# A change to a kernel

A Trainium2 kernel in Tile for eight cores. Each change is traced through the code before it is run; then its result is given, and at the end why.

## The inputs

From the reference program:

~~~python
kernel_name = 'mk_hybrid_d1_jaxref_r8_36182b'
~~~

The reference program's inputs, by name, type and shape, before any split over the cores:

~~~text
L0_attn_a_x: bfloat16 [2, 2048, 128]
L0_attn_a_Wq: bfloat16 [128, 128]
L0_attn_a_bq: bfloat16 [128]
L0_attn_a_Wk: bfloat16 [128, 128]
L0_attn_a_bk: bfloat16 [128]
L0_attn_a_Wv: bfloat16 [128, 128]
L0_attn_a_bv: bfloat16 [128]
L0_attn_a_Wo: bfloat16 [128, 128]
L0_attn_a_bo: bfloat16 [128]
L0_attn_b_W_up: bfloat16 [128, 128]
L0_attn_b_W_v: bfloat16 [128, 128]
L0_attn_b_W_proj: bfloat16 [128, 128]
L0_attn_b_identity: bfloat16 [128]
L0_attn_b_W_scan_raw: bfloat16 [128, 128]
L0_ffn_Wg: bfloat16 [128, 16]
L0_ffn_w1: bfloat16 [16, 128, 512]
L0_ffn_w2: bfloat16 [16, 512, 128]
~~~

## The kernel

This version passes the check below. Parts that the changes do not touch are left out, as marked.

~~~python
import numpy as np
import concourse.bass as bass
import concourse.tile as tile
from concourse import mybir
F32 = mybir.dt.float32
F16 = mybir.dt.float16
BF16 = mybir.dt.bfloat16
ALU = mybir.AluOpType
ACTF = mybir.ActivationFunctionType
AX = mybir.AxisListType
P = 128
CAP = 80
NE = 16
NS = NE * CAP
SAFE = 70.0
SEED = 1
GROUP = [list(range(8))]
PAD = 64
H = 64
def input_shard_spec():
    return {"L0_attn_a_x": ("core_a", None, None)}
def _polar_coeffs(l, n):
    out, u = [], 1.0
    for _ in range(n):
        if l / u >= 1 - 5e-6:
            c = ((15 / 8) / u, (-10 / 8) / u**3, (3 / 8) / u**5)
        else:
            q, r = (3 * l + u) / 4, (l + 3 * u) / 4
            for _ in range(100):
                A = np.array([[l, l**3, l**5, 1], [q, q**3, q**5, -1], [r, r**3, r**5, 1], [u, u**3, u**5, -1]])
# ... lines 31 to 33 left out
            c = (a, b, cc)
        out.append(tuple(float(v) for v in c))
        l = c[0] * l + c[1] * l**3 + c[2] * l**5
        u = 2 - l
    return out
def kernel(tc, ins, outs):
    K(tc, ins, outs).run()
class Order:
    LAT = {("DVE", "DVE"): 0.127, ("DVE", "PE"): 0.149, ("DVE", "ACT"): 0.128, ("DVE", "POOL"): 0.155,
# ... lines 43 to 45 left out
    MODE = 0.1085
    def __init__(self):
        self.ops, self.stream, self.kind = [], 0, 0
    def add(self, eng, dur, fn, deps, lock=None, unlock=None, mode=None, load=0.0, bank=None):
        self.ops.append((eng, dur, fn, sorted(set(deps)), lock, unlock, (self.stream, self.kind), mode, load, bank))
        self.kind += 1
        return len(self.ops) - 1
    def plan(self, users, holds, prio, look):
        ops, n, LAT = self.ops, len(self.ops), self.LAT
        left = [len(o[3]) for o in ops]
        ready, avail = {i for i in range(n) if not left[i]}, [0.0] * n
        free, held, lock_free, order, last, now, uses = {}, {}, {}, [], 0.0, None, {}
        while ready:
            best = None
            for i in ready:
                eng, dur, fn, deps, lock, unlock, _, mode, load, bank = ops[i]
                t = free.get(eng, 0.0)
                if mode is not None and mode != now:
                    t += self.MODE
                if avail[i] > t:
# ... lines 66 to 78 left out
            ready.discard(i)
            order.append(i)
            e = free[eng] = t + dur
            last = max(last, e)
            if mode is not None:
                now = mode
            if bank:
                for x in bank[1]:
                    w = ("w" if bank[0] == "r" else "r", x)
                    uses[w] = max(uses.get(w, 0.0), e + LAT[eng, "PE" if bank[0] == "r" else "DVE"])
            if lock:
                held[lock] = holds[i]
# ... lines 91 to 93 left out
            for u in users[i]:
                a = e + LAT[eng, ops[u][0]] + (ops[u][8] if eng != "PE" else 0.0)
                if a > avail[u]:
                    avail[u] = a
# ... lines 98 to 100 left out
        assert len(order) == n
        return last, order
    def emit(self, order):
        ops, n = self.ops, len(self.ops)
        if order is None:
            users, holds, tail = [[] for _ in ops], {}, [o[1] for o in ops]
            for i, o in enumerate(ops):
                for d in o[3]:
                    users[d].append(i)
                    if o[5] and ops[d][4] == o[5]:
                        holds[d] = holds.get(d, 0) + 1
# ... lines 112 to 114 left out
            rng, best = np.random.default_rng(SEED), None
            kinds = sorted({o[6] for o in ops})
            for k in range(2500):
                look = (0.01, 0.03, 0.06, 0.1, 0.2)[k % 5]
                if k < 25:
                    bias = {q: -2.0 * (k // 5) * (q[0] == 1) for q in kinds}
                else:
                    bias = {q: best[2][q] + rng.standard_normal() * (0.2 + 0.6 * (k % 3)) * (rng.random() < 0.2) for q in kinds}
                    look = best[3] if k % 3 else look
                p = self.plan(users, holds, [tail[i] + bias[ops[i][6]] for i in range(n)], look) + (bias, look)
                if best is None or p[0] < best[0]:
# ... lines 126 to 130 left out
class K:
    def __init__(self, tc, ins, outs):
        self.tc, self.nc, self.out = tc, tc.nc, outs[0]
        self.safe, self.order = False, None
        self.i = {k.replace("L0_", ""): v for k, v in ins.items()}
    def const(self, arr, name, dt, eng=None):
        nc = self.nc
        t = self.cp.tile(list(arr.shape), dt, name=name)
        np_dt = {F32: np.float32, F16: np.float16, BF16: mybir.dt.np(BF16) if hasattr(mybir.dt, "np") else None}[dt]
        if dt == BF16:
            import ml_dtypes
            np_dt = ml_dtypes.bfloat16
        d = nc.inline_tensor(np.ascontiguousarray(arr.astype(np_dt)), name="c_" + name)
        (eng or nc.sync).dma_start(out=t[:], in_=d[:])
        return t
    def core_const(self, arr, name, dt, idx):
        import ml_dtypes
        nc = self.nc
        t = self.cp.tile(list(arr.shape[1:]), dt, name=name)
        np_dt = {F32: np.float32, F16: np.float16, BF16: ml_dtypes.bfloat16}[dt]
        a2 = np.ascontiguousarray(arr.astype(np_dt).reshape(arr.shape[0], P, -1))
        d = nc.inline_tensor(a2, name="c_" + name)
        o = t[:]
        if len(t.shape) > 2:
            o = o.rearrange({3: "p a b -> p (a b)", 4: "p a b c -> p (a b c)"}[len(t.shape)])
        nc.sync.dma_start(out=o.unsqueeze(1) if False else o, in_=d[bass.ds(idx, 1), :, :].rearrange("o p f -> p (o f)"))
        return t
    def run(self):
# ... lines 159 to 178 left out
    def setup(self):
# ... lines 180 to 182 left out
        self.epsc = pp.tile([P, 1], F32, name="epsc")
        nc.vector.memset(self.epsc[:], 1e-5)
        self.xo = pp.tile([P, 4, P], BF16, name="xo")
        self.xall = pp.tile([P, 16, P], BF16, name="xall")
        self.wnat = pp.tile([P, 8, P], BF16, name="wnat")
        self.bqk = pp.tile([P, 2], BF16, name="bqk")
        self.bvo = pp.tile([P, 2, P], BF16, name="bvo")
# ... lines 190 to 219 left out
        self.st = [pp.tile([P, 4, PAD + P], F16, name="st%d" % k) for k in range(10)]
        self.at = [pp.tile([H, 4, 32], F16, name="at%d" % k) for k in range(2)]
        self.zeros = pp.tile([P, 512], F16, name="zeros")
        self.onec = pp.tile([P, 1], F16, name="onec")
        self.abad = pp.tile([P, 1], F16, name="abad")
        self.cnt = pp.tile([1, 3], mybir.dt.int32, name="cnt")
        self.wgc = pp.tile([P, NE], F32, name="wgc")
        self.boc = pp.tile([P, 1], F32, name="boc")
        self.bob = pp.tile([P, 1], BF16, name="bob")
        nc.sync.dma_start(out=self.bob[:], in_=i["attn_a_bo"][:].rearrange("(p o) -> p o", o=1))
        self.xT = pp.tile([P, 512], F32, name="xT")
        self.x1 = pp.tile([P, 4, P], F32, name="x1")
        self.x2 = pp.tile([P, 4, P], F32, name="x2")
        self.x3 = pp.tile([P, 4, P], F32, name="x3")
        self.x4 = pp.tile([P, 4, P], BF16, name="x4")
    def setup_late(self):
        nc, tc, i = self.nc, self.tc, self.i
        cp, pp = self.cp, self.pp
        wgb = self.wgb = pp.tile([P, NE], BF16, name="wgb")
        nc.sync.dma_start(out=wgb[:], in_=i["ffn_Wg"][:, :])
        self.wg = pp.tile([P, NE], F32, name="wg")
# ... lines 241 to 243 left out
        L = np.triu(np.ones((P, P)), 1)
# ... lines 245 to 279 left out
        def shift(s):
            G, H = np.zeros((P, P)), np.zeros((P, P))
            for gg_ in range(4):
                for dd in range(32):
                    src = gg_ - s
                    if src >= 0:
                        G[32 * src + dd, 32 * gg_ + dd] = 1
                    else:
                        H[32 * (src + 4) + dd, 32 * gg_ + dd] = 1
            return G, H
        self.sh = self.const(np.stack(shift(1) + shift(2), 1), "sh", F16)
        G, H = shift(1)
        sc = np.zeros((4, P, 6, P))
        for jj in range(4):
            for k in range(1, 4):
                sc[jj, :, 2 * k - 2] = eye if jj >= k else G
                sc[jj, :, 2 * k - 1] = 0 if jj >= k else H
        self.shc = self.core_const(sc, "shc", F16, self.j)
        fx = np.ones((4, P, 1)); fx[:2, :32] = 0
        self.fix = self.core_const(fx, "fix", F32, self.j)
        idn = self.idn = pp.tile([P, 4], BF16, name="idn")
        for gg_ in range(4):
            nc.sync.dma_start(out=idn[32 * gg_:32 * gg_ + 32, :], in_=i["attn_b_identity"][:].rearrange("(l d) -> d l", d=32))
        self.ident = pp.tile([P, 4], F16, name="ident")
        self.w1 = pp.tile([P, NE, 512], BF16, name="w1")
        self.w2 = pp.tile([P, NE, 4, P], BF16, name="w2")
# ... lines 306 to 308 left out
    def late_casts(self):
        nc = self.nc
        nc.vector.tensor_copy(out=self.wg[:], in_=self.wgb[:])
        nc.vector.tensor_copy(out=self.ident[:], in_=self.idn[:])
        nc.vector.tensor_copy(out=self.boc[:], in_=self.bob[:])
        nc.gpsimd.memset(self.zeros[:], 0.0)
        nc.gpsimd.memset(self.onec[:], 1.0)
        nc.gpsimd.memset(self.abad[:], 0.0)
        for s in self.st:
            nc.gpsimd.tensor_copy(out=s[:, :, 0:PAD], in_=self.ident[:].unsqueeze(2).to_broadcast([P, 4, PAD]))
        for a in self.at:
            nc.gpsimd.memset(a[:], 0.0)
    def ln(self, pool, x, n, tag, outs):
        nc = self.nc
        st = pool.tile([P, n, 6], F32, name="st_" + tag)
        mv = pool.tile([P, n, 2], F32, name="mv_" + tag)
        rs = pool.tile([P, n], F32, name="rs_" + tag)
# ... lines 326 to 334 left out
    def attention(self):
        nc, tc = self.nc, self.tc
        with tc.sbuf_pool(name="att", bufs=1) as ap, tc.sbuf_pool(name="attp", bufs=6) as ppool:
            self._attention(ap, ppool)
    def _attention(self, ap, ppool):
        nc, tc, pp = self.nc, self.tc, self.pp
        xno = ap.tile([P, 4, P], F16, name="xno")
        xn = ap.tile([P, 16, P], F16, name="xn")
        wT = pp.tile([P, 8, P], BF16, name="wT")
        xnT = ap.tile([P, 16, P], F16, name="xnT")
        xnoT = ap.tile([P, 4, P], F16, name="xnoT")
        kT = ap.tile([P, 2048], F16, name="kT")
        qT = ap.tile([P, 512], F16, name="qT")
        qx = ap.tile([P, 8, 512], F16, name="qx")
        va = ap.tile([P, 16, 16, 10], BF16, name="va")
        att = ap.tile([P, 4, P], F16, name="att")
        attT = ap.tile([P, 4, P], F16, name="attT")
        bqs = ap.tile([P, 2], F32, name="bqs")
        xb = ap.tile([P, 4, P], F32, name="xbo")
        xbT = ap.tile([P, 512], F32, name="xbT")
        self.wT = wT
        nc.gpsimd.memset(va[:, :, :, 8:9], 1.0)
        nc.vector.tensor_copy(out=bqs[:], in_=self.bqk[:])
        with tc.psum_pool(name="psx", bufs=1) as pS, tc.psum_pool(name="psm", bufs=2) as pM:
            po = [pS.tile([P, 512], F32, name="po%d" % b) for b in range(2)]
            for b in range(2):
                nc.vector.memset(po[b][:], 0.0)
            psv = [pS.tile([P, 2, 512], F32, name="S%d" % b) for b in range(2)]
            def wtrans(n, eng):
                ps = pM.tile([P, 512], BF16, name="ptw", tag="m")
                nc.tensor.transpose(ps[:, 0:P], self.wnat[:, n, :], self.idb[:])
                eng(out=wT[:, n, :], in_=ps[:, 0:P])
            act_copy = lambda out, in_: nc.scalar.copy(out, in_)
            wtrans(0, act_copy)
            wtrans(1, act_copy)
            self.ln(ap, self.xo, 4, "xo", [xno])
            ps = pM.tile([P, 512], F16, name="pto", tag="m")
            for g in range(4):
                nc.tensor.transpose(ps[:, g * P:(g + 1) * P], xno[:, g, :], self.idh[:])
            nc.scalar.copy(xnoT[:].rearrange("p g t -> p (g t)"), ps[:])
            nc.vector.tensor_scalar(bqs[:, 0:1], self.bqk[:, 0:1], float(8 ** -0.5), None, ALU.mult)
            nc.vector.tensor_copy(out=bqs[:, 1:2], in_=self.bqk[:, 1:2])
            pq = pM.tile([P, 512], F32, name="pq", tag="m")
            nc.tensor.matmul(pq[:], wT[:, 0, :], xnoT[:].rearrange("p g t -> p (g t)"), start=True, stop=True)
            nc.scalar.activation(qT[:], pq[:], ACTF.Identity, bias=bqs[:, 0:1], scale=float(8 ** -0.5))
            wtrans(2, act_copy)
            def chunk_ln(k0, k1):
                self.ln(ap, self.xall[:, k0:k1, :], k1 - k0, "xa%d" % k0, [xn[:, k0:k1, :]])
            def chunk_pe(k0, k1):
                ps = pM.tile([P, 512], F16, name="pta", tag="m")
                for k in range(k0, k1):
                    nc.tensor.transpose(ps[:, (k - k0) * P:(k - k0 + 1) * P], xn[:, k, :], self.idh[:])
                o, i_ = xnT[:, k0:k1, :].rearrange("p g t -> p (g t)"), ps[:, 0:(k1 - k0) * P]
                if k0 == 0:
                    nc.scalar.copy(o, i_)
                else:
                    nc.vector.tensor_copy(out=o, in_=i_)
            def chunk_kv(k0, k1):
                for _ in chunk_kv2(k0, k1):
                    pass
            def chunk_kv2(k0, k1):
                n = k1 - k0
                pk = pM.tile([P, 512], F32, name="pk", tag="m")
                nc.tensor.matmul(pk[:, 0:n * P], wT[:, 1, :], xnT[:, k0:k1, :].rearrange("p g t -> p (g t)"), start=True, stop=True)
                if k0 == 0:
                    nc.scalar.activation(kT[:, k0 * P:k1 * P], pk[:, 0:n * P], ACTF.Identity, bias=bqs[:, 1:2])
                else:
                    nc.vector.tensor_scalar(kT[:, k0 * P:k1 * P], pk[:, 0:n * P], bqs[:, 1:2], None, ALU.add)
                yield 0.6
                pv = pM.tile([P, 4, P], F32, name="pv", tag="m")
                for k in range(n):
                    nc.tensor.matmul(pv[:, k, :], xnT[:, k0 + k, :], wT[:, 2, :], start=True, stop=True)
                nc.vector.tensor_tensor(va[:, k0:k1, :, 0:8], pv[:, 0:n].rearrange("p k (h d) -> p k h d", d=8),
                                        self.bvo[:, 0, :].rearrange("p (h d) -> p h d", d=8).unsqueeze(1).to_broadcast([P, n, 16, 8]), ALU.add)
            chunk_ln(0, 1)
            chunk_pe(0, 1)
            qmask = lambda s: nc.vector.tensor_scalar(qx[:, s, :], qT[:], self.hmask[:, s:s + 1], None, ALU.mult)
            for s in range(2):
                qmask(s)
            chunk_kv(0, 1)
            for s in range(2, 4):
                qmask(s)
            chunk_ln(1, 4)
            self.setup_late()
            steps = []
            for us in ((0, 1), (2,), (3,)):
                for kb in range(16):
                    for u in us:
                        for ss in ([[2 * u], [2 * u + 1]] if kb < 8 else [[2 * u, 2 * u + 1]]):
                            steps.append((u, kb, ss))
            ns = len(steps)
            pts = {}
            def emit_S(i):
                u, kb, ss = steps[i]
                S, n = psv[i % 2], P - 8 * kb
                for si, s in enumerate(ss):
                    for b in range(2):
                        rhs = qx[64 * b:64 * b + 64, s, :].rearrange("p (g t) -> p g t", g=4)[:, :, 8 * kb:]
                        nc.tensor.matmul(S[:, b, 4 * n * si:4 * n * (si + 1)].rearrange("p (g t) -> p g t", g=4),
                                         kT[64 * b:64 * b + 64, kb * P:(kb + 1) * P], rhs, start=True, stop=True,
                                         tile_position=(64 * b, 0))
            def emit_exp(i):
                u, kb, ss = steps[i]
                S, n, nh = psv[i % 2], P - 8 * kb, 2 * len(ss)
                pt = ppool.tile([P, 1024], BF16, name="pt", tag="pt")
                ptv = pt[:, 0:nh * 4 * n]
                nc.scalar.activation(ptv.rearrange("p (b f) -> p b f", b=2), S[:, :, 0:4 * n * len(ss)], ACTF.Exp)
                band = ptv.rearrange("p (h g t) -> p h g t", h=nh, g=4)[:, :, :, 0:8]
                nc.vector.tensor_tensor(band, band, self.mask[:].unsqueeze(1).to_broadcast([P, nh, 4, 8]), ALU.mult)
                v = ptv.rearrange("p (h g t) -> p h g t", h=nh, g=4)
                for b in range(2):
                    for si, s in enumerate(ss):
                        pts.setdefault((u, kb), {})[2 * b + s - 2 * u] = v[:, b * len(ss) + si]
            def emit_PV(u, kb, heads):
                for c in (0, 2, 1, 3) if len(heads) < 4 else range(4):
                    if c not in heads:
                        continue
                    nc.tensor.matmul(po[u % 2][32 * c:32 * c + 9, :].rearrange("p (g t) -> p g t", g=4)[:, :, 8 * kb:],
                                     va[:, kb, 8 * (c // 2) + 2 * u + c % 2, 0:9], heads[c],
                                     start=(kb == 0), stop=(kb == 15), tile_position=(0, 32 * c), skip_group_check=True)
            def norm(u):
                raw = ppool.tile([P, 512], F32, name="raw", tag="raw", bufs=2)
                nc.vector.tensor_copy(out=raw[:], in_=po[u % 2][:])
                yield 1.0
                for g0 in (0, 2):
                    pb = pM.tile([P, 512], F32, name="pb", tag="m")
                    for g in (0, 1):
                        nc.tensor.transpose(pb[:, g * P:(g + 1) * P], raw[:, (g0 + g) * P:(g0 + g + 1) * P], self.idf[:])
                    pbv = pb[:, 0:2 * P].rearrange("p (g c d) -> p g c d", g=2, c=4)
                    rc = ppool.tile([P, 2, 4], F32, name="rc", tag="rc", bufs=2)
                    nc.vector.reciprocal(rc[:], pbv[:, :, :, 8])
                    for b in range(2):
                        nc.vector.tensor_tensor(att[:, g0:g0 + 2, 64 * b + 16 * u:64 * b + 16 * u + 16].rearrange("p g (i d) -> p g i d", i=2),
                                                pbv[:, :, 2 * b:2 * b + 2, 0:8],
                                                rc[:, :, 2 * b:2 * b + 2].unsqueeze(3).to_broadcast([P, 2, 2, 8]), ALU.mult)
                    yield 1.0
            def side():
                cks = ((1, 4), (4, 8), (8, 12), (12, 16))
                for q, ck in enumerate(cks):
                    chunk_pe(*ck)
                    yield (0.5 if q == 0 else 1.0)
                    for d in chunk_kv2(*ck):
                        yield d
                    if q < 3:
                        chunk_ln(*cks[q + 1])
                    yield (2.0 if q == 0 else 5.0)
                self.late_casts()
                for s in range(4, 8):
                    qmask(s)
                for n in (3, 4, 5, 6):
                    wtrans(n, nc.vector.tensor_copy)
                    yield 3.0
                yield 1.0
                ones = ap.tile([P, P], F32, name="wones")
                nc.gpsimd.memset(ones[:], -1.0 / P)
                yield 1.0
                ps = pM.tile([P, 512], F32, name="pwg", tag="m")
                nc.tensor.matmul(ps[:, 0:NE], ones[:], self.wg[:], start=True, stop=True)
                nc.vector.tensor_tensor(self.wgc[:], self.wg[:], ps[:, 0:NE], ALU.add)
                yield 2.0
                ps = pM.tile([P, 512], BF16, name="pxo", tag="m")
                for g in range(4):
                    nc.tensor.transpose(ps[:, g * P:(g + 1) * P], self.xo[:, g, :], self.idb[:])
                nc.vector.tensor_scalar(xbT[:], ps[:], self.boc[:], None, ALU.add)
                nc.gpsimd.tensor_tensor(xb[:], self.xo[:], self.bvo[:, 1, :].unsqueeze(1).to_broadcast([P, 4, P]), ALU.add)
                yield 2.0
                nrm = ap.tile([16, 6], F32, name="nrm")
                for k in range(5):
                    sq = ppool.tile([P, 512], BF16, name="sq", tag="sq", bufs=2)
                    a = qT[:] if k == 4 else kT[:, 512 * k:512 * k + 512]
                    nc.gpsimd.tensor_tensor(sq[:], a, a, ALU.mult)
                    yield 2.0
                    ps = pM.tile([P, 512], F32, name="pnr", tag="m")
                    nc.tensor.matmul(ps[0:16, :], self.hsum[:], sq[:], start=True, stop=True)
                    nc.vector.tensor_reduce(nrm[:, k:k + 1], ps[0:16, :], AX.X, ALU.max)
                    yield 2.0
                nc.vector.tensor_reduce(nrm[:, 5:6], nrm[:, 0:4], AX.X, ALU.max)
                nc.vector.tensor_scalar(nrm[:, 5:6], nrm[:, 5:6], nrm[:, 4:5], SAFE * SAFE, ALU.mult, ALU.is_lt)
                nc.vector.tensor_scalar(self.abad[0:16, :], nrm[:, 5:6], -1000.0, 1000.0, ALU.mult, ALU.add)
                yield
            gens, now = [[0.0, side()], [4.0, self.polar(ap, pM)]], 0.0
            emit_S(0)
            emit_S(1)
            ready = []
            def flush():
                while ready:
                    u, kb = ready.pop(0)
                    emit_PV(u, kb, pts.pop((u, kb)))
                    if kb == 15:
                        gens.append([now, norm(u)])
            for i in range(ns):
                emit_exp(i)
                if i + 2 < ns:
                    emit_S(i + 2)
                flush()
                u, kb, ss = steps[i]
                if len(pts[(u, kb)]) == 4:
                    ready.append((u, kb))
                now += 0.05 + len(ss) * 8 * (P - 8 * kb) * 0.00084
                for gen in list(gens):
                    if gen[0] <= now:
                        d = next(gen[1], self)
                        if d is self:
                            gens.remove(gen)
                        else:
                            gen[0] = max(gen[0] + (d or 1.6), now)
            flush()
            for gen in gens:
                for _ in gen[1]:
                    pass
            ps = pM.tile([P, 512], F16, name="pat", tag="m")
            for g in range(4):
                nc.tensor.transpose(ps[:, g * P:(g + 1) * P], att[:, g, :], self.idh[:])
            nc.scalar.copy(attT[:].rearrange("p g t -> p (g t)"), ps[:])
            pt = pM.tile([P, 512], F32, name="pxT", tag="m")
            nc.tensor.matmul(pt[:], wT[:, 3, :], attT[:].rearrange("p g t -> p (g t)"), start=True, stop=True)
            nc.vector.tensor_tensor(self.xT[:], pt[:], xbT[:], ALU.add)
            px = pM.tile([P, 4, P], F32, name="px", tag="m")
            for g in range(4):
                nc.tensor.matmul(px[:, g, :], attT[:, g, :], wT[:, 3, :], start=True, stop=True)
            nc.vector.tensor_tensor(self.x1[:], xb[:], px[:], ALU.add)
    def safe_attention(self):
        with self.tc.sbuf_pool(name="sat", bufs=1) as ap, self.tc.sbuf_pool(name="satp", bufs=2) as sp, self.tc.psum_pool(name="sap", bufs=1) as pS, \
                self.tc.psum_pool(name="sam", bufs=2) as pM:
            self._safe_attention(ap, sp, pS, pM)
    def _safe_attention(self, ap, sp, pS, pM):
        nc, wT = self.nc, self.wT
        t = lambda nm, dt, *sh: ap.tile([P] + list(sh), dt, name="s_" + nm)
        xno, xnoT, xn, xnT = t("xno", F16, 4, P), t("xnoT", F16, 512), t("xn", F16, 4, P), t("xnT", F16, 4, P)
        kT, qT, qx = t("kT", F16, 2048), t("qT", F16, 512), t("qx", F16, 8, 512)
        va, att, attT = t("va", BF16, 16, 16, 10), t("att", F16, 4, P), t("attT", F16, 512)
        bqs, tpos, key, bias = t("bqs", F32, 2), t("tpos", F32, 4), t("key", F16, 2048), t("bias", F32, 2048)
        def tr(dst, src, ident, dt):
            ps = pM.tile([P, 512], dt, name="s_tr", tag="m")
            for g in range(4):
                nc.tensor.transpose(ps[:, g * P:(g + 1) * P], src[:, g, :], ident[:])
            nc.vector.tensor_copy(out=dst, in_=ps[:])
        tp = np.stack([16 * np.arange(P)[:, None] + 4 * np.arange(4)[None, :] + j for j in range(4)])
        d = nc.inline_tensor(np.ascontiguousarray(tp.astype(np.float32)), name="c_tpos")
        nc.sync.dma_start(out=tpos[:], in_=d[bass.ds(self.j, 1), :, :].rearrange("o p f -> p (o f)"))
        d = nc.inline_tensor(np.ascontiguousarray(np.broadcast_to(np.arange(2048).astype(np.float16), (P, 2048))), name="c_key")
        nc.sync.dma_start(out=key[:], in_=d[:])
        nc.gpsimd.memset(va[:, :, :, 8:9], 1.0)
        nc.vector.tensor_scalar(bqs[:, 0:1], self.bqk[:, 0:1], float(8 ** -0.5), None, ALU.mult)
        nc.vector.tensor_copy(out=bqs[:, 1:2], in_=self.bqk[:, 1:2])
        self.ln(ap, self.xo, 4, "sxo", [xno])
        tr(xnoT[:], xno, self.idh, F16)
        pq = pM.tile([P, 512], F32, name="s_pq", tag="m")
        nc.tensor.matmul(pq[:], wT[:, 0, :], xnoT[:], start=True, stop=True)
        nc.scalar.activation(qT[:], pq[:], ACTF.Identity, bias=bqs[:, 0:1], scale=float(8 ** -0.5))
        for s in range(8):
            nc.vector.tensor_scalar(qx[:, s, :], qT[:], self.hmask[:, s:s + 1], None, ALU.mult)
        for c in range(4):
            self.ln(ap, self.xall[:, 4 * c:4 * c + 4, :], 4, "sx%d" % c, [xn])
            tr(xnT[:].rearrange("p g t -> p (g t)"), xn, self.idh, F16)
            pk = pM.tile([P, 512], F32, name="s_pk", tag="m")
            nc.tensor.matmul(pk[:], wT[:, 1, :], xnT[:].rearrange("p g t -> p (g t)"), start=True, stop=True)
            nc.vector.tensor_scalar(kT[:, 512 * c:512 * c + 512], pk[:], bqs[:, 1:2], None, ALU.add)
            pv = pM.tile([P, 4, P], F32, name="s_pv", tag="m")
            for k in range(4):
                nc.tensor.matmul(pv[:, k, :], xnT[:, k, :], wT[:, 2, :], start=True, stop=True)
            nc.vector.tensor_tensor(va[:, 4 * c:4 * c + 4, :, 0:8], pv[:].rearrange("p k (h d) -> p k h d", d=8),
                                    self.bvo[:, 0, :].rearrange("p (h d) -> p h d", d=8).unsqueeze(1).to_broadcast([P, 4, 16, 8]), ALU.add)
        for g in range(4):
            nc.vector.tensor_scalar(bias[:], key[:], tpos[:, g:g + 1], -1e30, ALU.is_gt, ALU.mult)
            for h in range(16):
                b, s = h // 8, h % 8
                S = pS.tile([P, 2048], F32, name="s_S", tag="S")
                for c in range(4):
                    nc.tensor.matmul(S[:, 512 * c:512 * c + 512], qx[64 * b:64 * b + 64, s, g * P:(g + 1) * P], kT[64 * b:64 * b + 64, 512 * c:512 * c + 512],
                                     start=True, stop=True, tile_position=(64 * b, 0))
                sm = sp.tile([P, 2048], F32, name="s_sm", tag="sm")
                nc.vector.tensor_tensor(sm[:], S[:], bias[:], ALU.add)
                m = sp.tile([P, 1], F32, name="s_m", tag="m")
                nc.vector.tensor_reduce(m[:], sm[:], AX.X, ALU.max)
                nc.vector.tensor_scalar(m[:], m[:], -1.0, None, ALU.mult)
                pe = sp.tile([P, 16, P], BF16, name="s_pe", tag="pe")
                nc.scalar.activation(pe[:].rearrange("p k t -> p (k t)"), sm[:], ACTF.Exp, bias=m[:])
                peT = sp.tile([P, 16, P], BF16, name="s_peT", tag="peT")
                for c in range(4):
                    tr(peT[:, 4 * c:4 * c + 4, :].rearrange("p k t -> p (k t)"), pe[:, 4 * c:4 * c + 4, :], self.idb, BF16)
                o = pM.tile([P, 16], F32, name="s_o", tag="o")
                for k in range(16):
                    nc.tensor.matmul(o[:, 0:9], peT[:, k, :], va[:, k, h, 0:9], start=(k == 0), stop=(k == 15))
                rc = sp.tile([P, 1], F32, name="s_rc", tag="rc")
# ... lines 620 to 622 left out
        px = pM.tile([P, 4, P], F32, name="s_px", tag="m")
# ... lines 624 to 628 left out
    def polar(self, ap, pM):
        nc = self.nc
        co = _polar_coeffs(1e-5, 10)
        aI = ap.tile([P, 10, P], F32, name="paI")
        for it in range(10):
            nc.gpsimd.tensor_scalar(aI[:, it, :], self.idf[:], co[it][0], None, ALU.mult)
        X = ap.tile([P, P], F32, name="pX0")
        nc.vector.tensor_copy(out=X[:], in_=self.wnat[:, 7, :])
        ones = ap.tile([P, P], F32, name="pones")
        nc.gpsimd.memset(ones[:], 1.0)
        ps = pM.tile([P, 512], F32, name="pp", tag="m")
        nc.tensor.matmul(ps[:, 0:P], X[:], X[:], start=True, stop=True)
        sq = ap.tile([P, P], F32, name="psq")
        nrm = ap.tile([P, 1], F32, name="pnrm")
        nc.scalar.activation(sq[:], ps[:, 0:P], ACTF.Square, accum_out=nrm[:])
        yield
        ps = pM.tile([P, 512], F32, name="pp", tag="m")
        nc.tensor.matmul(ps[:, 0:1], ones[:], nrm[:], start=True, stop=True)
        sc = ap.tile([P, 1], F32, name="psc")
        nc.scalar.activation(sc[:], ps[:, 0:1], ACTF.Ln)
        nc.scalar.activation(sc[:], sc[:], ACTF.Exp, scale=-0.25)
        Xs = ap.tile([P, P], F32, name="pXs")
        nc.vector.tensor_scalar(Xs[:], X[:], sc[:], None, ALU.mult)
        yield
        ps = pM.tile([P, 512], F32, name="pp", tag="m")
        nc.tensor.transpose(ps[:, 0:P], Xs[:], self.idf[:])
        XT = ap.tile([P, P], F32, name="pXT0")
        nc.vector.tensor_copy(out=XT[:], in_=ps[:, 0:P])
        yield
        X = Xs
        for it, (a, b, c) in enumerate(co):
            ps = pM.tile([P, 512], F32, name="pp", tag="m")
            nc.tensor.matmul(ps[:, 0:P], X[:], X[:], start=True, stop=True)
            A = ap.tile([P, P], F32, name="pA", tag="pA", bufs=2)
            nc.vector.tensor_copy(out=A[:], in_=ps[:, 0:P])
            bA = ap.tile([P, P], F32, name="pbA", tag="pbA", bufs=2)
            nc.vector.scalar_tensor_tensor(bA[:], A[:], b, aI[:, it, :], ALU.mult, ALU.add)
            yield
            ps = pM.tile([P, 512], F32, name="pp", tag="m")
            nc.tensor.matmul(ps[:, 0:P], A[:], A[:], start=True, stop=True)
            B = ap.tile([P, P], F32, name="pB", tag="pB", bufs=2)
            nc.vector.scalar_tensor_tensor(B[:], ps[:, 0:P], c, bA[:], ALU.mult, ALU.add)
            yield
            ps = pM.tile([P, 512], F32, name="pp", tag="m")
            nc.tensor.matmul(ps[:, 0:P], XT[:], B[:], start=True, stop=True)
            XX = ap.tile([P, 2, P], F32, name="pXX", tag="pXX", bufs=2)
            nc.vector.tensor_copy(out=XX[:, 0, :], in_=ps[:, 0:P])
            if it + 1 < len(co):
                yield 0.8
                ps = pM.tile([P, 512], F32, name="pp", tag="m")
                nc.tensor.matmul(ps[:, 0:P], B[:], XT[:], start=True, stop=True)
                nc.vector.tensor_copy(out=XX[:, 1, :], in_=ps[:, 0:P])
            X, XT = XX[:, 0, :], XX[:, 1, :]
            yield
        Wh = ap.tile([P, P], F16, name="pWh")
        nc.vector.tensor_copy(out=Wh[:], in_=X)
        self.wx = self.pp.tile([P, 4, 2, P], F16, name="wx")
        for l in range(4):
            ps = pM.tile([P, 512], F32, name="pp", tag="m")
# ... lines 688 to 691 left out
    def ffn(self, x, xT, tag, xo):
        with self.tc.sbuf_pool(name=tag, bufs=1) as ap:
            with self.tc.psum_pool(name=tag + "ps", bufs=2) as pM, self.tc.psum_pool(name=tag + "po", bufs=1) as pO, \
                    self.tc.manual_schedule(engines={mybir.EngineType.PE}):
                self._ffn(x, xT, tag, xo, ap, pM, pO)
    def dense(self, x, xo, ap, pM, xn16, oh, gv):
        nc = self.nc
        xnT = ap.tile([P, 512], F16, name="dxnT")
        h = ap.tile([P, 4, 512], F16, name="dh")
        w = ap.tile([P, 4, NE], F32, name="dw")
        acc = ap.tile([P, 4, P], F32, name="dacc")
        nc.vector.tensor_copy(out=acc[:], in_=x[:])
        nc.vector.tensor_tensor(w[:], oh, gv[:].unsqueeze(2).to_broadcast([P, 4, NE]), ALU.mult)
        ps = pM.tile([P, 512], F16, name="dpt", tag="m")
# ... lines 706 to 708 left out
        for e in range(NE):
            for k in range(4):
                ph = pM.tile([P, 512], F32, name="dph", tag="m")
                nc.tensor.matmul(ph[:], self.w1[:, e, k:512:4], xnT[:], start=True, stop=True)
                nc.scalar.activation(h[:, k, :], ph[:], ACTF.Relu)
            for g in range(4):
                py = pM.tile([P, P], F32, name="dpy", tag="y")
# ... lines 716 to 719 left out
    def _ffn(self, x, xT, tag, xo, ap, pM, pO):
        nc, tc = self.nc, self.tc
        t = lambda nm, dt=F32, sh=(4, NE): ap.tile([P] + list(sh), dt, name=nm)
        bc = lambda a: a.unsqueeze(2).to_broadcast([P, 4, NE])
        tt, ts, stt, red, mm = nc.vector.tensor_tensor, nc.vector.tensor_scalar, nc.vector.scalar_tensor_tensor, nc.vector.tensor_reduce, nc.tensor.matmul
        pl = pM.tile([P, 4, NE], F32, name="pl", tag="m")
# ... lines 726 to 737 left out
        pc = pM.tile([P, 4, NE], F32, name="pc", tag="m")
        for g in range(4):
            mm(pc[:], self.Lh[:], oh[:, g, :].unsqueeze(1).to_broadcast([P, 4, NE]), start=(g == 0), stop=False, skip_group_check=True)
        for g in range(3):
            mm(pc[:, g + 1:4, :], self.idh[:], oh[:, g, :].unsqueeze(1).to_broadcast([P, 3 - g, NE]), start=False, stop=(g == 2), skip_group_check=True)
        nc.gpsimd.memset(pre[:, 0, :], 0.0)
        if tag == "f1":
# ... lines 745 to 755 left out
        xn16 = ap.tile([P, 4, P], F16, name="xn16")
# ... lines 757 to 770 left out
        def logits():
            tt(lm[:], pl[:], bc(mx[:]), ALU.subtract)
            nc.gpsimd.tensor_tensor(lm[:], lm[:], bc(rs[:]), ALU.mult)
        gm, gl, gv = t("gm"), t("gl", sh=(4,)), t("gv", sh=(4,))
        wv = t("wv", F16, (8, 2 * 64))
        def validity0():
            nc.scalar.activation(lm[:], lm[:], ACTF.Exp)
            red(gs[:], lm[:], AX.X, ALU.add)
            nc.vector.reciprocal(gate[:], gs[:])
            nc.gpsimd.tensor_tensor(wv[:, :, 0:64], rcv[:, :, 64:128], self.rB[:, :, 0:1].to_broadcast([P, 8, 64]), ALU.mult)
            nc.gpsimd.tensor_tensor(wv[:, :, 64:128], rcv[:, :, 0:64], self.rB[:, :, 1:2].to_broadcast([P, 8, 64]), ALU.mult)
        def validity1():
            pv = pM.tile([P, 4, NE], F32, name="pv_", tag="m")
# ... lines 784 to 791 left out
            if not self.safe:
                i = int(tag == "f2")
                pn = pM.tile([P, 512], F32, name="pn", tag="m")
# ... lines 795 to 818 left out
        psb = pM.tile([P, 512], F32, name="psb", tag="m")
        for g in range(4):
            mm(psb[0:CAP, g * P:(g + 1) * P], slh[:, g:g + 1].to_broadcast([P, CAP]), self.idh[:], start=True, stop=True)
        slb = ap.tile([CAP, 512], F16, name="slb")
# ... lines 823 to 825 left out
        def gather(c):
            a, b = bounds[c] * CAP, bounds[c + 1] * CAP
            pg = pM.tile([P, 512], F32, name="pg", tag="m")
            for g in range(4):
                mm(pg[:, 0:b - a], xn16[:, g, :], ohs[:, g, a:b], start=(g == 0), stop=(g == 3))
            nc.scalar.copy(xg[:, a:b], pg[:, 0:b - a])
        ohT = ap.tile([CAP, NE, 512], F16, name="ohT")
        y = ap.tile([CAP, NE, P], F16, name="y")
        po = pO.tile([P, 4, P], F32, name="po")
        hs = {}
        def up(e):
            ts(ohT[:, e, :], slb[:], self.iota_k[0:CAP, e:e + 1], None, ALU.is_equal)
            ph = pM.tile([P, 4, CAP], F32, name="ph", tag="h")
            for k in range(4):
                mm(ph[:, k, :], self.w1[:, e, k:512:4], xg[:, e * CAP:(e + 1) * CAP], start=True, stop=True)
            h = ap.tile([P, 4, CAP], F16, name="h", tag="h", bufs=4)
            nc.scalar.activation(h[:], ph[:], ACTF.Relu)
            hs[e] = h
        def down(e):
            h = hs.pop(e)
            py = pM.tile([P, P], F32, name="py", tag="y")
            for k in range(4):
                mm(py[0:CAP, :], h[:, k, :], self.w2[:, e, k, :], start=(k == 0), stop=(k == 3))
            nc.vector.tensor_copy(out=y[:, e, :], in_=py[0:CAP, :])
        def back(e):
            for g in range(4):
                mm(po[:, g, :], ohT[:, e, g * P:(g + 1) * P], y[:, e, :], start=False, stop=(e == NE - 1 and g == 3), skip_group_check=True)
        mm(po[:].rearrange("p g c -> p (g c)"), self.idh[:], self.zeros[:], start=True, stop=False, skip_group_check=True)
        gather(0)
        gather(1)
# ... lines 856 to 871 left out
    def combine(self, od, h, L, R, new, deps):
        nc = self.nc
        T = self.st_tiles[h]
# ... lines 875 to 878 left out
        def f_v():
            for b in range(2):
                for l in range(4):
                    for a in range(2):
                        mm(pv[:, a, H * b:H * b + H], self.wx[64 * a:64 * a + 64, l, b, :], y[64 * a:64 * a + 64, l, :],
                           start=(l == 0), stop=(l == 3), tile_position=(64 * a, 0))
        def f_p(l, n):
            tt(prod[:, l:l + n], L[:, l:l + n, :].unsqueeze(2).to_broadcast([P, n, 4, H]), R.unsqueeze(1).to_broadcast([P, n, 4, H]), ALU.mult)
        sc = ps[0:H, 256:320].rearrange("p (g c) -> p g c", g=4)
        sc3 = ps[0:H, 256:320].rearrange("p (q m) -> p q m", m=4)
        def f_sc(l0, l1):
            for l in range(l0, l1):
                for m in range(4):
                    mm(sc[:, :, 4 * l + m], prod[:, l, m, :], self.bones[:], start=True, stop=True)
        def f_bc():
            for l in range(4):
                for g in range(4):
                    mm(vb[g // 2][:, g % 2, H * l:H * l + H], self.slm[32 * g:32 * g + 32, l, :], aT[32 * g:32 * g + 32, :], start=True, stop=True, tile_position=(32 * g, 0))
        def f_ss():
            for l in range(4):
                mm(q[:, H * l:H * l + H], self.ssum[:, l, :], aT[:], start=True, stop=True)
# ... lines 900 to 902 left out
        def f_k(g0):
            for g in (g0, g0 + 1):
                mm(z[32 * g:32 * g + 32, :], self.stk[:], pz[:, g].rearrange("p l t -> p (l t)"), start=True, stop=True, tile_position=(0, 32 * g), skip_group_check=True)
        def f_n():
            for l in range(4):
                mm(q[:, H * l:H * l + H], self.nones[:, l, :], zq[:, l, :], start=False, stop=(l == 3), skip_group_check=True)
        A = od.add
        od.stream, od.kind = h, 0
        Y = A("POOL", 0.623, lambda: nc.gpsimd.tensor_tensor(y[:], L, R, ALU.add), deps)
        PV = A("PE", 0.477, f_v, [Y], lock="v", mode="64x128", bank=("w", ("v0", "v1")))
        SV = A("ACT", 0.264, lambda: nc.scalar.copy(v[:].rearrange("p (a b) t -> p a (b t)", a=2), pv[:, :, 0:2 * H]), [PV], unlock="v", bank=("r", ("v0", "v1")))
        C = []
        for l in range(4):
            p = A("DVE", 0.202, lambda l=l: f_p(l, 1), deps)
            C.append(A("PE", 0.162 if l == 0 else 0.2, lambda l=l: f_sc(l, l + 1), [p] + C[-1:], mode="128x64", load=0.053, bank=("w", (h,))))
        MX = A("DVE", 0.131, lambda: nc.vector.tensor_reduce(mx[:], sc3, AX.X, ALU.max), C, bank=("r", (h,)))
        E_ = A("DVE", 0.135, lambda: tt(e[:], sc3, mx[:].unsqueeze(2).to_broadcast([H, 16, 4]), ALU.subtract), [MX], bank=("r", (h,)))
        AT = A("ACT", 0.147, lambda: act(at[:, :, 0:16], e[:].rearrange("p (g l) m -> p g (l m)", g=4), ACTF.Exp, scale=float(32 ** -0.5)), [E_])
        TR = A("PE", 0.053, lambda: mm(pT, at[:].rearrange("p g c -> p (g c)"), self.idh[0:H, 0:H], start=True, stop=True), [AT], mode="64x128", load=0.02, bank=("w", (h,)))
        TC = A("DVE", 0.131, lambda: nc.vector.tensor_copy(out=aT[:], in_=pT), [TR], bank=("r", (h,)))
        BC = A("PE", 0.27, f_bc, [TC], lock="pb", mode="32x128")
        SS = A("PE", 0.212, f_ss, [TC], mode="128x128", bank=("w", (h,)))
        AB = A("ACT", 0.478, lambda: nc.scalar.copy(ab[:], pbv[1]), [BC], unlock="pb")
# ... lines 926 to 928 left out
        NS_ = A("PE", 0.213, lambda: mm(q, self.idb[:], S2[:], start=True, stop=False, skip_group_check=True), [S2_], mode="128x128", bank=("w", (h,)))
        K0 = A("PE", 0.213, lambda: f_k(0), [Z0], mode="128x32", bank=("w", ("v%d" % h,)))
        K1 = A("PE", 0.213, lambda: f_k(2), [Z1], mode="128x32", bank=("w", ("v%d" % h,)))
        ZQ = A("ACT", 0.264, lambda: act(fl(zq), z, ACTF.Square), [K0, K1], bank=("r", ("v%d" % h,)))
        N_ = A("PE", 0.212, f_n, [ZQ, NS_], mode="128x128")
        LN = A("ACT", 0.264, lambda: act(lr[:], q, ACTF.Ln), [N_], bank=("r", (h,)))
        EX = A("ACT", 0.307, lambda: act(r[:], lr[:], ACTF.Exp, scale=-0.5), [LN])
        ZC = A("ACT", 0.264, lambda: nc.scalar.copy(fl(zc), z), [K0, K1], bank=("r", ("v%d" % h,)))
        ZR = A("DVE", 0.202, lambda: tt(fl(zr), fl(zc), r[:], ALU.mult), [EX, ZC])
        return [A("DVE", 0.202, lambda: tt(new, zr[:], L, ALU.add), [ZR])]
    def scan(self):
        nc, tc, pp = self.nc, self.tc, self.pp
        with tc.sbuf_pool(name="scan", bufs=1) as ap, tc.sbuf_pool(name="scw", bufs=2) as sp:
            st = self.st
            q0 = ap.tile([P, 4, P], F16, name="q0")
            vb = ap.tile([P, 4, P], F16, name="vb")
            qa = ap.tile([P, 8, 4, P], F16, name="qa")
            xn = ap.tile([P, 4, P], F16, name="xns")
            xT = ap.tile([P, 4, P], F16, name="xTs")
            wpx = ap.tile([P, 4, P], F16, name="wpx")
            with tc.psum_pool(name="sc0", bufs=2) as pM:
                self.ln(ap, self.x2, 4, "sc", [xn])
                pt = pM.tile([P, 512], F16, name="pt", tag="t")
# ... lines 952 to 954 left out
                for w, dst in ((4, q0), (5, vb)):
                    pq = pM.tile([P, 4, P], F32, name="pq", tag="q")
                    for l in range(4):
                        for g in range(4):
                            nc.tensor.matmul(pq[32 * g:32 * g + 32, l, :], self.wT[:, w, 32 * l:32 * l + 32], xT[:, g, :], start=True, stop=True, tile_position=(0, 32 * g), skip_group_check=True)
                    nc.scalar.copy(dst[:], pq[:])
                    if w == 4:
# ... lines 962 to 965 left out
                wph = ap.tile([P, P], F16, name="wph")
                nc.vector.tensor_copy(out=wph[:], in_=self.wT[:, 6, :])
                pw = pM.tile([P, 4, P], F32, name="pw", tag="q")
# ... lines 969 to 971 left out
                px2 = pM.tile([P, 512], F32, name="px2", tag="q")
                for g in range(4):
                    nc.tensor.transpose(px2[:, g * P:(g + 1) * P], self.x2[:, g, :], self.idf[:])
                x2T = ap.tile([P, 512], F32, name="x2T")
                nc.scalar.copy(x2T[:], px2[:])
                aa = [None] + [ap.tile([P, 4, P], F16, name="aa%d" % k) for k in (1, 2, 3)]
                for k in (1, 2, 3):
                    src = nc.tensor.snap((self.pid // 4) * 4 + (self.pid + (4 - k)) % 4, min_val=0, max_val=7) if False else (self.pid // 4) * 4 + (self.pid + (4 - k)) % 4
                    qs = qa[:, bass.ds(src, 1), :, :].rearrange("p o l t -> p (o l) t")
                    pa = pM.tile([P, 4, P], F32, name="pa", tag="q")
# ... lines 982 to 985 left out
            with tc.psum_pool(name="scv", bufs=1) as pV, tc.manual_schedule(engines={mybir.EngineType.PE, mybir.EngineType.Activation, mybir.EngineType.DVE, mybir.EngineType.Pool}):
                vbt = [pV.tile([P, 2, 512], F32, name="vb%d" % k) for k in range(2)]
                pvt = pV.tile([P, 2, 512], F32, name="pvt")
                self.st_tiles = []
                for h in range(2):
                    m = lambda nm, dt, *sh: ap.tile([P] + list(sh), dt, name=nm + str(h))
                    hf = lambda nm, dt, *sh: ap.tile([H] + list(sh), dt, name=nm + str(h))
                    self.st_tiles.append(dict(
                        vb=vbt, pv=pvt, z=pvt[:, h, 256:256 + 4 * H], ps=pV.tile([P, 512], F32, name="ps%d" % h),
# ... lines 995 to 997 left out
                q1 = ap.tile([P, 4, P], F16, name="q1")
                q1m = ap.tile([P, 4, P], F16, name="q1m")
                fx = ap.tile([P, 4], F32, name="fx")
                hs = lambda a, h: a[:, :, H * h:H * h + H]
                od = Order()
                def fix():
                    nc.vector.tensor_tensor(fx[:], q1m[:, :, 0], self.ident[:], ALU.subtract)
                    nc.vector.scalar_tensor_tensor(q1m[:, :, 0], fx[:], self.fix[:], self.ident[:], ALU.mult, ALU.add)
                done = [[], []]
                for h in range(2):
                    d = self.combine(od, h, hs(aa[3], h), hs(aa[2], h), hs(q1m, h), [])
                    d2 = [od.add("DVE", 0.333, fix, d)] if h == 0 else d
                    done[h] = self.combine(od, h, hs(aa[1], h), hs(q0, h), hs(q1, h), d) + d2
                for h in range(2):
                    done[h] = self.combine(od, h, hs(q1m, h), hs(q1, h), st[0][:, :, PAD + H * h:PAD + H * h + H], done[h])
                lv = 0
                def f_pl(h, s, c):
                    o, pl = PAD + H * h, self.st_tiles[h]["ps"][:, 0:4 * H].rearrange("p (l t) -> p l t", l=4)
                    nc.tensor.matmul(pl, self.sh[:, 2 * s - 2, :], c[:, :, o:o + H], start=True, stop=False)
                    nc.tensor.matmul(pl, self.sh[:, 2 * s - 1, :], c[:, :, o - 1:o + H - 1], start=False, stop=True)
                def f_lf(h):
                    nc.scalar.copy(self.st_tiles[h]["lf"][:].rearrange("p l t -> p (l t)"), self.st_tiles[h]["ps"][:, 0:4 * H])
                for s in (1, 2):
                    c, prev = st[lv], list(done)
                    for h in range(2):
                        o = PAD + H * h
                        dp = prev[0] + (prev[1] if h else [])
                        pl = od.add("PE", 0.43, lambda h=h, s=s, c=c: f_pl(h, s, c), dp, mode="128x128", bank=("w", (h,)))
                        lf = od.add("ACT", 0.264, lambda h=h: f_lf(h), [pl], bank=("r", (h,)))
# ... lines 1027 to 1029 left out
                while s < P:
                    c, prev = st[lv], list(done)
                    for h in range(2):
                        o = PAD + H * h
                        done[h] = self.combine(od, h, c[:, :, o - s:o - s + H], c[:, :, o:o + H], st[lv + 1][:, :, o:o + H], prev[0] + (prev[1] if h else []))
                    lv += 1
                    s *= 2
                self.order = od.emit(self.order)
            cur = lv
            qv = ap.tile([P, 4, P], F16, name="qv")
            nc.vector.tensor_tensor(qv[:], st[cur][:, :, PAD:], vb[:], ALU.mult)
            with tc.psum_pool(name="scy", bufs=1) as pY:
                pt = pY.tile([P, 4, 512], F32, name="pyT")
                py = pY.tile([P, 4, 512], F32, name="py")
                for l in range(4):
                    for g in range(4):
                        nc.tensor.matmul(pt[:, g, 0:P], wpx[32 * g:32 * g + 32, l, :], qv[32 * g:32 * g + 32, l, :], start=(l == 0), stop=(l == 3), tile_position=(32 * g, 0))
                nc.vector.tensor_tensor(self.xT[:].rearrange("p (g t) -> p g t", g=4), x2T[:].rearrange("p (g t) -> p g t", g=4), pt[:, :, 0:P], ALU.add)
                for l in range(4):
                    for g in range(4):
                        nc.tensor.matmul(py[:, g, 0:P], qv[32 * g:32 * g + 32, l, :], wpx[32 * g:32 * g + 32, l, :], start=(l == 0), stop=(l == 3), tile_position=(32 * g, 0))
                nc.vector.tensor_tensor(self.x3[:], self.x2[:], py[:, :, 0:P], ALU.add)
    def store(self):
        nc, tc = self.nc, self.tc
        with tc.sbuf_pool(name="fin", bufs=1) as ap:
            ev = ap.tile([P, 4, 8, P], BF16, name="ev")
            with tc.collective(replica_groups=GROUP, shared_outs=[ev[:]], sems=1) as cc:
                (sem,) = cc.sems
                cc.remote_dma_broadcast_einops(ev[:], self.x4[:], remote_sem=sem, repeat="R p g c -> S p g R c")
                cc.wait_inc(sem, 16, acquire=[ev[:]])
            ov = self.out.rearrange("b (p g j) c -> b p g (j c)", g=4, j=4)
            for b in range(2):
                (nc.sync if b else nc.scalar).dma_start(out=ov[b], in_=ev[:, :, 4 * b:4 * b + 4, :].rearrange("p g j c -> p g (j c)"))
~~~

## The check

Each version is built for the chip and then run in the instruction-level simulator with its race detector on. The run must end, and the outputs must be finite and agree with the reference within bounds. A version can fail by a data race, a semaphore race, a deadlock, NaN or inf, wrong values, a read of memory that it has not written, or a refusal by the build. The simulator fills memory that was never written with NaN and refuses most reads of bytes that still belong to an earlier tile. Tile gives a tile its slot at its first write; tiles of one tag take their slots in the order in which the code first writes them, while other ready work may be reordered; a deadlock over slots is found when the kernel is built. The race detector takes semaphore waits and drains, with what follows from them, as order. Queue order serves between TensorE's matmuls and transposes, except in the row-tile case below; on another engine it does not order a compute instruction's write after an earlier compute instruction's read, whatever the distance. It also counts as data races, when nothing orders them, two engines on one PSUM bank and 32-partition quadrant, reads included; two matmuls from different row tiles of one tiling mode into one bank and quadrant; and two Pool instructions in which different Q7 cores both read or both write the same 16 partitions, the cores being counted from each operand's start partition. A wait on an engine's compute instruction covers its earlier compute instructions. Most reads of SBUF or PSUM bytes last written under another tensor's name are refused, padding included.

## Change 1, to the kernel above

~~~diff
--- before.py
+++ after.py
@@ -416,12 +416,18 @@
                 qmask(s)
             chunk_ln(1, 4)
             self.setup_late()
+            last = list(range(5)) + [k for p in zip(range(5, 10), range(15, 10, -1)) for k in p] + [10]
+            kbs = [list(range(16))] * 3 + [last]
+            keys = []
+            for u in range(4):
+                cum = 0
+                for kb in kbs[u]:
+                    keys.append((0.01 if (u, kb) == (1, 0) else 0.5 * u + cum / 1088.0, u, kb))
+                    cum += P - 8 * kb
             steps = []
-            for us in ((0, 1), (2,), (3,)):
-                for kb in range(16):
-                    for u in us:
-                        for ss in ([[2 * u], [2 * u + 1]] if kb < 8 else [[2 * u, 2 * u + 1]]):
-                            steps.append((u, kb, ss))
+            for _, u, kb in sorted(keys):
+                for ss in ([[2 * u], [2 * u + 1]] if kb < 8 else [[2 * u, 2 * u + 1]]):
+                    steps.append((u, kb, ss))
             ns = len(steps)
             pts = {}
             def emit_S(i):
@@ -451,7 +457,7 @@
                         continue
                     nc.tensor.matmul(po[u % 2][32 * c:32 * c + 9, :].rearrange("p (g t) -> p g t", g=4)[:, :, 8 * kb:],
                                      va[:, kb, 8 * (c // 2) + 2 * u + c % 2, 0:9], heads[c],
-                                     start=(kb == 0), stop=(kb == 15), tile_position=(0, 32 * c), skip_group_check=True)
+                                     start=(kb == 0), stop=(kb == kbs[u][-1]), tile_position=(0, 32 * c), skip_group_check=True)
             def norm(u):
                 raw = ppool.tile([P, 512], F32, name="raw", tag="raw", bufs=2)
                 nc.vector.tensor_copy(out=raw[:], in_=po[u % 2][:])
@@ -477,10 +483,11 @@
                         yield d
                     if q < 3:
                         chunk_ln(*cks[q + 1])
+                    if q in (1, 2):
+                        for s in (2 * q + 2, 2 * q + 3):
+                            qmask(s)
                     yield (2.0 if q == 0 else 5.0)
                 self.late_casts()
-                for s in range(4, 8):
-                    qmask(s)
                 for n in (3, 4, 5, 6):
                     wtrans(n, nc.vector.tensor_copy)
                     yield 3.0
@@ -520,8 +527,10 @@
                 while ready:
                     u, kb = ready.pop(0)
                     emit_PV(u, kb, pts.pop((u, kb)))
-                    if kb == 15:
-                        gens.append([now, norm(u)])
+                    if kb == kbs[u][-1]:
+                        gen = norm(u)
+                        next(gen)
+                        gens.append([now, gen])
             for i in range(ns):
                 emit_exp(i)
                 if i + 2 < ns:
~~~

### Trace

1. Hunks.
   - Hunk 1 replaces the nested `steps` loop with a sort on `keys`, and adds `last`, `kbs`, `keys` and `cum`. It decides the order in which `emit_S`, `emit_exp` and `emit_PV` touch `kT`, `qx`, `va`, `psv[i % 2]` and `po[u % 2]`.
   - Hunk 2 changes `stop` to `kb == kbs[u][-1]`.
   - Hunk 3 moves `qmask(4..7)` within `side`, from after `late_casts` to q=1 (s=4,5) and q=2 (s=6,7).
   - Hunk 4 starts `norm(u)` once inside `flush`, so the `raw` copy is emitted there. Tags: `raw` (2 bufs), `m` (2 bufs), `pt` (6 bufs).

2. Does the new list cover every (u, kb)? `zip(range(5, 10), range(15, 10, -1))` flattens to 5,15,6,14,7,13,8,12,9,11. With 0..4 in front and 10 behind, that is 16 distinct values. For u=0..2 the list is 0..15. The widths add to 16·128 − 8·120 = 1088, so each u spans 0.5u up to below 0.5u+1. Within a u, `cum` only grows, and the exception (1,0) at 0.01 is still the first of u=1. So kb=0 is first and `kbs[u][-1]` is last for every u. The `ss` halves of one (u, kb) stay adjacent.

3. The order by key. u=0: kb0 0, kb1 .118, kb2 .228, kb3 .331, kb4 .426, kb5 .515, kb6 .596, kb7 .669, kb8 .735, kb9 .794, kb10 .846, kb11 .890, kb12 .926. u=1: kb0 .01, kb1 .618, kb2 .728, kb3 .831, kb4 .926.
   Step numbers: 0-1 (0,0); 2-3 (1,0); 4-5 (0,1); 6-7 (0,2); 8-9 (0,3); 10-11 (0,4); 12-13 (0,5); 14-15 (0,6); 16-17 (1,1); 18-19 (0,7); 20-21 (1,2); 22 (0,8); 23 (0,9); 24-25 (1,3); 26 (0,10); 27 (0,11); then (0,12) and (1,4) in either order.
   u=0 now moves through kb nearly twice as fast as before, while `side` writes `kT` and `va` by the same clock. Is any `emit_S` traced before its `kT` chunk?

4. First chunk. A half step at kb adds 0.05 + 0.00672·(128 − 8kb): kb0 .910, kb1 .856, kb2 .803, kb3 .749, kb4 .695, kb5 .641, kb6 .588, kb7 .534.
   - Iteration 0: now .91, `side` runs `chunk_pe(1,4)` and yields 0.5; its time becomes max(.5, .91) = .91.
   - Iteration 1: now 1.82, `chunk_kv2(1,4)` writes `kT` for kb 1..3 and yields 0.6; time 1.82.
   - Iteration 2: `emit_S(4)` is the first read of kb=1, traced after that write. At the end, now 2.73, `va` 1..3 is written, `chunk_ln(4,8)` follows, time 3.82.
   The PV of (0,1) comes at iteration 6. The margin on `kT` is a single iteration, and the early (1,0) supplies it: without it step 2 would be (0,1), emitted at iteration 0.

5. Second chunk. Iteration 3: now 3.64, nothing. Iteration 4: 4.50, `chunk_pe(4,8)`, time 4.82. Iteration 5: 5.35, `kT` 4..7, time 5.42. Iteration 6: 6.16, `va` 4..7, `chunk_ln(8,12)`, `qmask(4)` and `qmask(5)`, time 10.42. (0,4) is step 10, whose `emit_S` is in iteration 8. It follows iteration 5.

6. Third chunk. now runs 6.96, 7.71, 8.46, 9.15, 9.85, then iteration 12: 10.49, `chunk_pe(8,12)`, time 11.42. Iteration 13: 11.13, nothing. Iteration 14: 11.72, `kT` 8..11, time 12.02. Iteration 15: 12.30, `va` 8..11, `chunk_ln(12,16)`, `qmask(6)`, `qmask(7)`, time 17.02. (0,8) is step 22, S at iteration 20. Six iterations of margin.

7. Last chunk. Iterations 16..21 bring now to 16.69; iteration 22, a full kb=8 step of .910, gives 17.60: `chunk_pe(12,16)`, time 18.02. Iteration 23: 18.40, `kT` 12..15, time 18.62. Iteration 24: 19.15, `va` 12..15. (0,12) is step 28 at the earliest, S at iteration 26, PV later. u=3 takes kb=15 after kb=5, far later. So every read of `kT` and `va` follows its write in trace order, and Tile turns that into semaphores.

8. Is `qx` filled in time? u=2 starts at key 1.0 and u=3 at 1.5, long after step 28, while slices 4..7 are written in iterations 6 and 15. `qmask` reads `qT` and `hmask`, which the calls for s=0..3 already read, and no added write touches a slice being read. It is the same `tensor_scalar` with a pointer scalar in SBUF.

9. Can u=2 enter `po[0]` before u=0 has left it? (0,15) has key 1080/1088 = .9926; (2,0) has 1.0; u=1's kb=5 has 1.0147. Let (0,15) be step j. PV(0,15) is emitted in the flush of iteration j+1, and `next(gen)` emits `raw <- po[0]` right behind it. (2,0) takes steps j+1 and j+2, so its PV with `start=True` comes at iteration j+3. The write after read is traced in the right order. For `po[1]`: (1,15) 1.4926, (3,0) 1.5, the same order.

10. Accumulation for u=3 out of kb order. The Trainium skill's PSUM page says a first matmul clears the bits of its bank and quadrants, and later ones add where the bit is set. kb=0 writes all 512 columns of each head's quadrant, so kb=15 (t ≥ 120) followed by kb=6 (t ≥ 48) only adds. The four heads sit in quadrants 32c, so one head's clear cannot reach another. The changed `stop` falls on the real last matmul; that page gives the last flag no effect, and `skip_group_check=True` is kept. The causal band in `emit_exp` depends on kb alone.

11. Do slots still turn? `pt`: a (u, kb) has at most two tiles, freed by a PV one iteration after its last exp, so about four of six are live. `raw`: norm(0), norm(1), norm(2) and norm(3) are about half a u-span apart, some 16 units of now, while a norm ends after a few yields of 1.0. `next(gen)` touches no `m` tile, and each `pb`, `pk`, `pv` and `ps` of the generators is read out before its yield. No tile of tag `m` is held across another's turn.

12. Generator protocol. `gen` inside `flush` is local; `now` is read from the enclosing scope as before. `gens.append([now, gen])` resumes at the first `pb` part. For norm(3) the closing `flush()` emits `raw`, and the drain loop emits the rest before `att` is transposed. The lines of `polar` that are left out run by the same clock; the total of now is unchanged, about 63, because the set of steps is the same.

13. Weighing. Nothing found fails. The riskiest new access is `emit_S(4)` reading `kT` for kb=1 in iteration 2. It closes on `chunk_kv2(1,4)` in iteration 1, thanks to `0.01 if (u, kb) == (1, 0)`. The second is the reuse of `po[0]`, closed by `next(gen)` in `flush`. The forecast is a pass.

Verdict before the run: it passes the check (chance of passing: 91 in 100).

### Result

The version passed the check.

## Why change 1 passed

A near version read memory that it had not written, or went out of bounds:

~~~text
concourse.bass_interp.WorkerFailure: Worker process crashed during simulation: 1 (exit code 1), 2 (exit code 1), 3 (exit code 1), 4 (exit code 1), 5 (exit code 1), 6 (exit code 1), 7 (exit code 1), 8 (exit code 1)
Worker 1 raised RuntimeError: Attempt to read data for sbuf tensor qx_185 (id: 49) accessed memory that's uninitialized
(The other workers' errors are in this exception's `raised`, and on stderr.)
~~~

From that version to this one:

~~~diff
--- before.py
+++ after.py
@@ -484,8 +484,9 @@
                     if q < 3:
                         chunk_ln(*cks[q + 1])
+                    if q in (1, 2):
+                        for s in (2 * q + 2, 2 * q + 3):
+                            qmask(s)
                     yield (2.0 if q == 0 else 5.0)
                 self.late_casts()
-                for s in range(4, 8):
-                    qmask(s)
                 for n in (3, 4, 5, 6):
                     wtrans(n, nc.vector.tensor_copy)
~~~

The place that separates the two versions is `qx` slices 4 to 7, which `emit_S` reads for u=2 and u=3. With the new order, u=0 (24 steps) and `kb` 0 to 4 of u=1 (10 steps) come first, so (2,0) is step 34. Its `emit_S(34)`, reading slice 4, is traced in iteration 32.

The line that keeps it right is `if q in (1, 2):` with `qmask(s)`, which writes slices 4 and 5 in iteration 6 and 6 and 7 in iteration 15.

The near version kept `for s in range(4, 8):` behind `self.late_casts()`. By the printed clock, `side` sets its resume time to 23.62 in iteration 24. `now` is about 23.43 after iteration 31 and 23.69 after iteration 32. So `qmask(4)` is traced at the end of iteration 32, just after the read. Tile takes a dependency from traced order, so that read waits for no write. The message names this tensor, `qx_185`, as uninitialized; it names no slice or instruction, but by the clock slice 4 is the only one read before its write, since `emit_S(35)`, which reads slice 5, comes in iteration 33.

The rule comes from the check's text and the message: most reads of never-written memory are refused, `emit_S`'s read of `qx` among them. In the kernel before the change, u=2 began only after all of u=0 and u=1, long after `late_casts`.

On a chip. No chip run of this version is shown, and a pass in the simulator leaves that open.

The trace in hindsight. The forecast was right. Step 8 decided it: the slices are written "in iterations 6 and 15", and the read falls in iteration 32. Its "long after step 28" overstates the distance, since (2,0) is step 34, six steps later. It did not test the old position, where the write comes at the end of iteration 32, just after the read.

Step 11 is false in "half a u-span apart, some 16 units of now": `norm(2)` to `norm(3)` is about 7.8, since only the second half of u=3 (7.80) remains. The slots still turn, as a norm needs only a few units.

Step 13 is false in calling `emit_S(4)` the "riskiest new access": the old loop also began with (0,0), (1,0), (0,1), two steps each, so that read and its one-iteration margin were there before the change.

The `kT` and `va` iterations of steps 4 to 7 recount correctly, as do the keys of steps 3 and 9. The pass settles the doubts about `po` reuse, out-of-order accumulation and slots for the simulator. Step 12 rested partly on the left-out end of `polar`.

To carry over. When a change reorders loop steps that read slices written by a generator resumed on an estimated clock, compute for each slice the iteration of its first traced read and of its write; a gap of one iteration decides.
